# Transformer layer: layer norm, squared causal attention, top-2 expert feed-forward

A Trainium2 kernel in raw Bass, and a series of changes to it. Each change is traced through the code, then its result is given.

The kernel normalizes `x`, projects it to queries, keys, values and gate logits, and runs causal attention quad by quad, four heads at a time. It routes each row to two experts and adds both branches to the input. Here B = 4, T = 1024 and C = 128, so TB = 8, NQ = 16, NH = 24 and MID = 7. Every engine has its own instruction stream with runtime loops, and scores pass through PSUM banks into rings of eight `U` and eight `W` buffers. Only explicitly counted semaphores order the engines and the DMAs; stores of attention results count on `s_out` and `y_out`, one pair per quad parity.

## The inputs

The reference program's inputs, by name, type and shape:

~~~text
L0_attn_x: float32 [4, 1024, 128]
L0_attn_W_attn: float32 [128, 384]
L0_attn_b_attn: float32 [384]
L0_attn_W_proj: float32 [128, 128]
L0_attn_b_proj: float32 [128]
L0_attn_score_gain: float32 []
L0_ffn_gate_w: float32 [128, 8]
L0_ffn_gate_b: float32 [8]
L0_ffn_w1: float32 [8, 128, 256]
L0_ffn_b1: float32 [8, 256]
L0_ffn_w2: float32 [8, 128, 256]
L0_ffn_b2: float32 [8, 256]
L0_ffn_wg: float32 [8, 256, 256]
L0_ffn_bg: float32 [8, 256]
L0_ffn_w3: float32 [8, 256, 128]
L0_ffn_b3: float32 [8, 128]
~~~

## The kernel

This version passes the check below. Parts that the changes do not touch are left out, as marked.

~~~python
from contextlib import ExitStack
import concourse.bass as bass
from concourse import mybir
F32 = mybir.dt.float32
BF16 = mybir.dt.bfloat16
I32 = mybir.dt.int32
ALU = mybir.AluOpType
ACT = mybir.ActivationFunctionType
AX = mybir.AxisListType.X
P = 128
LN_EPS = 1e-5
SMALL = 1e-6
HUGE = 1e30
TINY = 1e-37
HALF = 512
TERMS = ((0, 3, 0), (3, 5, 1), (5, 6, 2))
NK = 6
VW = 10
SUM_R, SUM_U = 8, 9
def wait(engine, semaphore, value):
    if isinstance(value, int) and value <= 0:
        return
    engine.wait_ge(semaphore, value)
def layer_kernel(nc, x, w_attn, b_attn, w_proj, b_proj, score_gain, gate_w, gate_b,
                 w1, b1, w2, b2, wg, bg, w3, b3, out):
    B, T, C = x.shape
    E, _, F = w1.shape
    H = 16
    D = C // H
    N = B * T
    NT = N // P
    TB = T // P
    assert C == P and D == 8 and F == 2 * P
    TOPK = 2
    NX = -(-(N * TOPK + E * (P - 1)) // P)
    NX += -NX % 4
    XW = C + 2
    NQ = B * H // 4
    CH = T // HALF
    STEPS = [(c, j) for c in range(CH) for j in range(TB) if P * j < HALF * (c + 1)]
    NS = len(STEPS)
    NH = 2 * NS
    LOW = [max(0, P * j - HALF * c) for c, j in STEPS]
    DIAG = [P * j >= HALF * c for c, j in STEPS]
    ND = 2 * sum(DIAG)
    masks_to = lambda y: y // NH * ND + sum(DIAG[z // 2] for z in range(y % NH + 1))
    PIECES, MCOLS = [], TB - 1
# ... lines 48 to 63 left out
    NP = len(PIECES)
    ENDS = [max(k for k in range(NS) if STEPS[k][0] == c) for c in range(CH)]
    LAST = [2 * max(k for k in range(NS) if STEPS[k][0] == c) + 1 for c in range(CH)]
    PLAN = ["V", "VA", "V", "VA", "V", "VA", "VA", "VA", "", "V", "", "", "V", "", "", "",
            "V", "VA", "V", "VA", "V", "VA", "VA", "VA"]
    PIECE_OF = [(h, e) for h in range(NH) for e in PLAN[h]]
    assert len(PIECE_OF) == NP
    R_POOL = {1, 3, 5, 7, 8, 10, 12, 14, 17, 19, 21, 23}
    RLAG, AVLAG = 2, 5
    NU, NW = 8, 8
    NSLOT, NPB = 5, 2
    QUAD_SLOTS = -(-4 * NS // NSLOT) * NSLOT
    slot_of = lambda n: n % (4 * NS) % NSLOT
    def slot_free(n):
        q, k = divmod(n, 4 * NS)
        v = q * QUAD_SLOTS + k - NSLOT
        return v // QUAD_SLOTS * 4 * NS + min(v % QUAD_SLOTS + 1, 4 * NS)
    def pieces_done(m, engine):
        q, k = divmod(m, NP)
        return q * sum(e == engine for _, e in PIECE_OF) + sum(e == engine for _, e in PIECE_OF[:k + 1])
    NE = B - 1
    MID = NQ // 2 - 1
    def by_pool(i, y):
        if isinstance(i, int) and (i == 0 and y < POOL_FROM or i > 0 and y < 0):
            return False
        return y % NH in R_POOL
    POOL_FROM = 2 * NH - 8
    DRAIN = ((0, 1), (2, 3), (4, 5))
    ROUTE_M, ROUTE_PLACES, ROUTE_STEPS = 13, 30, 33
    ctx = ExitStack()
    with ctx:
        def sb(name, shape, dt=F32):
            return ctx.enter_context(nc.sbuf_tensor(name, shape, dt))
        def sem(name):
            return ctx.enter_context(nc.semaphore(name))
        def dram(name, shape, dt=F32):
            return nc.dram_tensor(name, shape, dt, kind="Internal").ap()
# ... lines 101 to 138 left out
        w12, wgs, w3s, b12, bgs, b3s = [weights.enter_context(nc.sbuf_tensor(name, shape, F32)) for name, shape in (
# ... lines 140 to 143 left out
        x_t, xnT_all = [weights.enter_context(nc.sbuf_tensor(name, shape, F32)) for name, shape in (
            ("x_t", [P, NT, C]), ("xnT_all", [P, B, T]))]
        qkf = x_t[:, :, :].rearrange("p n c -> p (n c)").rearrange("p (a s t) -> p a s t", a=2, s=2)
        xnb = [weights.enter_context(nc.sbuf_tensor(f"xnb{i}", [P, TB, C], F32)) for i in range(2)]
        xnT = [weights.enter_context(nc.sbuf_tensor(f"xnT{i}", [P, T], F32)) for i in range(2)]
        vb = [weights.enter_context(nc.sbuf_tensor(f"vb{i}", [P, 4, TB, 4, VW], F32)) for i in range(2)]
        rest = weights.enter_context(nc.sbuf_tensor("rest", [P, 2, T], F32))
        weights.close()
        gat = sb("gat", [P, 2, NT, C])
        mrow_l, sums_l, fw_l = sb("mrow_l", [P, 1, H, TB]), sb("sums_l", [P, 2, 1, P]), sb("fw_l", [P, 3, P])
        yT_l = sb("yT_l", [P, T])
        sb("rest_of_weights", [P, E * (7 * F + 3 * C) - 2 * NT * C - T - 6 * P])
        xt = [xt4[:, i, :] for i in range(4)]
        bank = [ctx.enter_context(nc.psum_tensor(f"bank{i}", [P, 2, HALF], F32)) for i in range(4)]
        c_pool, c_vec = sem("constants_pool"), sem("constants_vec")
        w_in, w_ffn = sem("small_weights_in"), sem("ffn_weights_in")
        x_in, w_late = sem("x_in"), sem("late_weights_in")
        s_gain = sem("gain_sign")
        ln_v, ln_s = sem("ln_vector"), sem("ln_sqrt")
        xnb_ready, tr_done, xnT_ready = sem("xnb_ready"), sem("xn_transposed"), sem("xnT_ready")
        xnT_kept = sem("xnT_kept")
        q_mm, k_mm, v_mm, g_mm = sem("q_mm"), sem("k_mm"), sem("v_mm"), sem("gate_mm")
        qk_f = sem("qk_float_ready")
        v_ev, lg_ev, k_mean, m_mm = sem("v_evacuated"), sem("logits_evacuated"), sem("k_mean"), sem("k_mean_mm")
        part_a, part_v, part_p = sem("part_rounded"), sem("part_rest"), sem("last_part_rounded")
        part_out = [sem(f"parts_stored{b}") for b in range(B)]
# ... lines 170 to 189 left out
        B_POOL = 2
# ... lines 191 to 194 left out
        def tmp(name, shape, dt=F32):
            return phase.enter_context(nc.sbuf_tensor(name, shape, dt))
# ... lines 197 to 209 left out
        phase.enter_context(nc.sbuf_tensor("before_parts", [P, (NU + NW) * 2 * HALF - (B - 1) * 3 * T], F32))
        parts = tmp("parts", [P, B, 2, 3, T], BF16)
        phase.close()
        U = [tmp(f"U{i}", [P, 2, HALF]) for i in range(NU)]
        W = [tmp(f"W{i}", [P, 2, HALF]) for i in range(NW)]
# ... lines 215 to 218 left out
        QS = [tmp(f"QS{i}", [P, 2, T], BF16) for i in range(2)]
        KS = [tmp(f"KS{i}", [P, 4, T], BF16) for i in range(2)]
        VS = [tmp(f"VS{i}", [P, TB, 4, VW]) for i in range(2)]
# ... lines 222 to 242 left out
        def rows_of(ap, n):
            return ap.to_broadcast([P, n])
        score = lambda n: bank[slot_of(n) // 2][:, slot_of(n) % 2, :]
        piece = lambda m: bank[2 + m % NPB][:, 1, :]
        def piece_sums(engine, bs, to, quads):
            for e in "VA":
                engine.wait_ge(p_used[e], pieces_done(NP * quads - 1, e))
            by_n = msum[:, :, :, :].rearrange("p (b q) g n -> p n b (q g)", b=B)
            for n in range(TB):
                if n == TB - 1:
                    engine.memset(to[:, :, :, n], 0.0).then_inc(m_row, 1)
                elif TB - 1 + n < MCOLS:
                    engine.tensor_tensor(to[:, :, :, n], by_n[:, n, bs, :], by_n[:, TB - 1 + n, bs, :], ALU.add).then_inc(m_row, 1)
                else:
                    engine.tensor_copy(to[:, :, :, n], by_n[:, n, bs, :]).then_inc(m_row, 1)
        def rest_of(engine, b):
            for n in range(2):
                for s in (1, 0):
                    engine.wait_ge(part_a, 4 * b + 2 * n + 2 - s)
                    if n == 0:
                        wait(engine, part_p, 2 * b - s)
                    else:
                        engine.wait_ge(part_v, 4 * b + 2 - s)
                    engine.tensor_tensor(rest[:, s, :], rest[:, s, :] if n else qkf[:, b % 2, s, :],
                                         parts[:, b, s, n, :], ALU.subtract).then_inc(part_v, 1)
        def experts(engine, t):
            at = 4 * (t - 1) if not isinstance(t, int) or t else 0
            return nc.values_load_multi_w_load_instructions(
                te[0:1, at:at + 8] if isinstance(at, int) else te[0:1, bass.ds(at, 8)], engines=[engine],
                min_val=0, max_val=E - 1, skip_runtime_bounds_check_because="te is a minimum with E - 1")[1]
        block = ctx.enter_context(nc.Block())
        @block.sync
        def _(sp):
            for b in range(B):
                wait(sp, x_in, 16 * b)
                sp.dma_start(x_t[:, b * TB:(b + 1) * TB, :], x_v[:, b * TB:(b + 1) * TB, :]).then_inc(x_in, 16)
            sp.wait_ge(c_pool, 13)
            empty_rows = xs_d.rearrange("(k four p) c -> p k four c", four=4, p=P)
            for k in range(4):
                sp.dma_start(empty_rows[:, :, k, :], xt4[:, k:k + 1, :].to_broadcast([P, NX // 4, XW])).then_inc(z_out, 16)
            with sp.Fori(0, B // 2) as i:
                for par in range(2):
                    sp.wait_ge(v_ev, i * 2 + par + 3)
                    for hq in range(4):
                        sp.dma_start(v_d[i * 8 + par * 4 + hq].rearrange("p t n -> p (t n)"),
                                     vb[par][:, hq].rearrange("p t g n -> p (t g n)")).then_inc(v_out[par], 16)
            def load_quad(q, par):
                for r in range(2):
                    rows = slice(64 * r, 64 * r + NK * D)
                    sp.dma_start(QS[par][rows, :, :], qk_q[0, q, r]).then_inc(qk_in[par], 16)
                    sp.dma_start(KS[par][rows, r::2, :], qk_q[1, q, r]).then_inc(qk_in[par], 16)
                sp.dma_start(VS[par][:, :, :, :].rearrange("p t g n -> p t (g n)"), v_d[q]).then_inc(qk_in[par], 16)
            def store_quad(q, i, par):
                sp.wait_ge(acc_ev, (q + 1) * CH)
                for k, at in enumerate((SUM_R, SUM_U)):
                    sp.dma_start(s_q[q, k], yq[par][at::32, :, :].rearrange("g c n -> g (c n)")).then_inc(s_out[par], 16)
                for g in range(4):
                    sp.dma_start(y_d[q * 4 + g], yq[par][32 * g:32 * g + D, :, :].rearrange("p c n -> p (c n)"),
                                 ).then_inc(y_out[par], 16)
            for b in range(B):
                for s in (1, 0):
                    sp.wait_ge(part_p, 2 * b + 2 - s)
                    for k, to, part in TERMS:
                        some = parts[:, b, 1, 0:to - k, :] if s else \
                            parts[:, b, 0, part:part + 1, :].to_broadcast([P, to - k, T])
                        sp.dma_start(qk_d[s, b * P:(b + 1) * P, k:to, :], some).then_inc(part_out[b], 16)
                if b == 1:
                    for par in range(2):
                        sp.wait_ge(v_out[par], 64 * (B // 2) + 1)
                    sp.wait_ge(part_out[0], 96)
                    sp.wait_ge(c_vec, 10)
                    load_quad(0, 0)
            load_quad(1, 1)
            for b in range(B):
                sp.wait_ge(part_out[b], 96)
            for to, w in ((w12[:, :, 0:F], w1), (w12[:, :, F:2 * F], w2)):
                sp.dma_start(to, w.rearrange("e c n -> c e n")).then_inc(w_ffn, 16)
            for e in range(E):
                sp.dma_start(wgs[:, e, :, :], wg[e].rearrange("(k p) n -> p k n", p=P)).then_inc(w_ffn, 16)
                sp.dma_start(w3s[:, e, :, :], w3[e].rearrange("(k p) n -> p k n", p=P)).then_inc(w_ffn, 16)
            for to, v, n in ((b12[:, :, 0:F], b1, F), (b12[:, :, F:2 * F], b2, F), (bgs[:, :, :], bg, F), (b3s[:, :, :], b3, C)):
                sp.dma_start(to, v.rearrange("(a e) n -> a e n", a=1).to_broadcast([P, E, n])).then_inc(w_ffn, 16)
            def next_quad(i, par):
                store_quad(i * 2 + par, i, par)
                sp.wait_ge(u_used, i * (2 * NH) + (par + 1) * NH)
                load_quad(i * 2 + (par + 2), par)
# ... lines 329 to 335 left out
            def ffn_sp(i, k):
                wait(sp, f["tx"], i - 3)
                sp.dma_start(xt[k][:, :], xs_t[i]).then_inc(fx[k], 16)
            for i in range(8):
                ffn_sp(i, i % 4)
            def load_y(b):
                sp.dma_start(yT[b][:, :], y_d[b * H:(b + 1) * H].rearrange("h d t -> (h d) t")).then_inc(y_in[b], 16)
            def ffn_tiles_sp(lo, hi):
                with sp.Fori(lo, hi) as t:
                    for k in range(4):
                        ffn_sp(t * 4 + k, k)
            sp.wait_ge(r_used, MID * 2 * NH)
            sp.wait_ge(u_used, MID * 2 * NH)
            for par in range(2):
                sp.wait_ge(s_out[par], 32 * (2 * NE))
                sp.wait_ge(y_out[par], 64 * (2 * NE))
            for k in range(2):
                sp.dma_start(sums[:, k, :, :], s_d[k, 0:NE * H].rearrange("(b h) (n t) -> (h n) b t", b=NE, t=P)).then_inc(sums_in, 16)
            store_quad(2 * MID - 1, MID - 1, 1)
            ffn_tiles_sp(2, 3)
            sp.dma_start(xr[:, :, :], x_v).then_inc(x_again, 16)
            ffn_tiles_sp(3, 4)
            for b in range(NE):
                load_y(b)
            ffn_tiles_sp(4, 7)
# ... lines 361 to 368 left out
            load_quad(NQ - 1, 1)
            for stored in fy:
                sp.wait_ge(stored, 16 * NX // 4)
            y_v = ys_d[0:TOPK * N].rearrange("(k t p) c -> p k t c", k=TOPK, p=P)
            for b in range(B):
                for k in range(TOPK):
                    tiles = slice(b * TB, (b + 1) * TB)
                    sp.dma_start(gat[:, k, tiles, :], y_v[:, k, tiles, :]).then_inc(gathered[b], 16)
            for par in range(2):
                sp.wait_ge(s_out[par], 32 * MID)
                sp.wait_ge(y_out[par], 64 * MID)
            h_in = 4 * (2 * MID - 4 * NE)
            for k in range(2):
                sp.dma_start(sums_l[0:h_in * TB, k, 0, :], s_d[k, NE * H:NE * H + h_in].rearrange("h (n t) -> (h n) t", t=P),
                             ).then_inc(sums_in, 16)
            sp.dma_start(yT_l[0:h_in * D, :], y_d[NE * H:NE * H + h_in].rearrange("h d t -> (h d) t")).then_inc(y_in[NE], 16)
            for par in range(2):
                sp.wait_ge(acc_ev, (2 * MID + par + 1) * CH)
                rows = slice((h_in + 4 * par) * TB, (h_in + 4 * par + 4) * TB)
                for k, at in enumerate((SUM_R, SUM_U)):
# ... lines 389 to 394 left out
            def store(lo, hi):
                sp.dma_start(out_v[:, lo:hi, :], xr[:, lo:hi, :]).then_inc(res_out, 16)
# ... lines 397 to 406 left out
        def _(pool):
            pool.memset(ident[:, :], 0.0).then_inc(c_pool, 1)
            pool.memset(tri[:, :], 0.0).then_inc(c_pool, 1)
            pool.memset(ones[:, :], 1.0).then_inc(c_pool, 1)
            pool.memset(sel[:, :, :], 0.0).then_inc(c_pool, 1)
            pool.memset(xt4[:, :, :], 0.0).then_inc(c_pool, 1)
            pool.wait_ge(c_pool, 5)
            pool.iota(xt4[:, :, C], [[P, 4]], base=N * TOPK, channel_multiplier=1,
                      allow_small_or_imprecise_dtypes=True).then_inc(c_pool, 1)
            pool.affine_select(out=ident[:, :], in_=ident[:, :], compare_op=ALU.not_equal, fill=1.0, base=0,
                               pattern=[[-1, P]], channel_multiplier=1).then_inc(c_pool, 1)
            pool.affine_select(out=tri[:, :], in_=ones[:, :], compare_op=ALU.is_gt, fill=0.0, base=0,
                               pattern=[[1, P]], channel_multiplier=-1).then_inc(c_pool, 1)
            pool.affine_select(out=causal[:, :], in_=ones[:, :], compare_op=ALU.is_ge, fill=0.0, base=0,
                               pattern=[[1, P]], channel_multiplier=-1).then_inc(c_pool, 1)
            pool.affine_select(out=sel[:, :, :].rearrange("p a (m d) -> p a m d", d=D),
                               in_=sel[:, :, :].rearrange("p a (m d) -> p a m d", d=D), compare_op=ALU.not_equal, fill=1.0,
                               base=0, pattern=[[-1, TB], [-TB, H], [0, D]], channel_multiplier=1).then_inc(c_pool, 1)
            pool.iota(iota8[:, :], [[1, E]], base=-E, channel_multiplier=0,
                      allow_small_or_imprecise_dtypes=True).then_inc(c_pool, 1)
            pool.iota(iota_t[:, :], [[P, NT]], base=0, channel_multiplier=0,
                      allow_small_or_imprecise_dtypes=True).then_inc(c_pool, 1)
            pool.iota(iota_x[:, :], [[1, NX + 4]], base=-1, channel_multiplier=0,
                      allow_small_or_imprecise_dtypes=True).then_inc(c_pool, 1)
            pool.wait_ge(c_pool, 13)
            rest_of(pool, 0)
            pool.wait_ge(z_out, 16 * 4)
            pool.wait_ge(route, ROUTE_STEPS)
            for k in range(TOPK):
                wait(pool, xs_out, 16 * k * NT)
                pool.iota(xn_row[:, :, C], [[P, NT]], base=k * N, channel_multiplier=1,
                          allow_small_or_imprecise_dtypes=True).then_inc(row_end, 1)
                pool.tensor_copy(xn_row[:, :, C + 1], prob[:, :, k]).then_inc(row_end, 1)
                pool.wait_ge(row_end, 2 * k + 2)
                for t in range(NT):
                    pool.indirect_dma_start(xs_d, bass.IndirectOffsetOnAxis(pos[:, k, t:t + 1], 0),
                                            xn_row[:, t, :], None).then_inc(xs_out, 16)
            def attention_pool(i, first, drain, start=0):
                for x in range(start, 2 * NH):
                    if not drain and DIAG[x % NH // 2]:
                        pool.wait_ge(w_done, i * (4 * NH) + 2 * (x + 1))
                        pool.tensor_tensor(W[x % NW][:, :, 0:P], W[x % NW][:, :, 0:P],
                                           causal[:, :].unsqueeze(1).to_broadcast([P, 2, P]),
                                           ALU.mult).then_inc(w_mask, 1)
                    y = x - 1
                    if (y < start and first) or (y >= 0 and drain) or not by_pool(i, y):
# ... lines 453 to 458 left out
                    pool.tensor_tensor(W[y % NW][:, :, 0:w], W[y % NW][:, :, 0:w], W[y % NW][:, :, 0:w],
                                       ALU.mult).then_inc(r_ready[y % NW], 1)
            pool.wait_ge(w_mask, masks_to(POOL_FROM - 1))
            attention_pool(0, True, False, POOL_FROM)
            with pool.Fori(1, MID) as i:
# ... lines 464 to 467 left out
            def x_and_bias(b):
                pool.wait_ge(x_again, 16)
                pool.wait_ge(w_late, 48)
                some = xr[:, b * TB:(b + 1) * TB, :]
                pool.tensor_tensor(some, some, bp[:, :].unsqueeze(1).to_broadcast([P, TB, C]), ALU.add).then_inc(res_x, 1)
            def times_scale(b):
                pool.wait_ge(y_in[b], 16)
                pool.wait_ge(sc_in[b], 16)
                pool.tensor_tensor(yT[b][:, :], yT[b][:, :], scale[b][:, :], ALU.mult).then_inc(yn_ready, 1)
# ... lines 477 to 492 left out
            for b in range(B_POOL):
                tiles = slice(b * TB, (b + 1) * TB)
                pool.wait_ge(gathered[b], 16 * TOPK)
                for k in range(TOPK):
                    wait(pool, res_p, b * TOPK + k)
                    pool.tensor_tensor(xr[:, tiles, :], xr[:, tiles, :], gat[:, k, tiles, :], ALU.add).then_inc(res_p, 1)
        @block.scalar
        def _(act):
# ... lines 501 to 504 left out
            act.dma_start(wgate[:, :], gate_w).then_inc(w_in, 16)
            act.dma_start(bgate[:, :], rows_of(row(gate_b), E)).then_inc(w_late, 16)
            act.dma_start(wp[:, :], w_proj).then_inc(w_late, 16)
            act.dma_start(bp[:, :], rows_of(row(b_proj), C)).then_inc(w_late, 16)
            act.wait_ge(ln_v, 3 * B + 1)
            act.activation(lnw[:, 1, :], lnw[:, 0, :], ACT.Sqrt).then_inc(ln_s, 1)
            act.wait_ge(w_in, 16 * 5)
            act.activation(gsign[:, 0:1], gain[:, :], ACT.Sign).then_inc(s_gain, 1)
            act.activation(gsign[:, 1:2], gain[:, :], ACT.Abs).then_inc(s_gain, 1)
            act.wait_ge(s_gain, 1)
            act.activation(bq_s[:, :], bq[:, :], ACT.Copy, scale=gsign[:, 0:1]).then_inc(s_gain, 1)
            act.wait_ge(s_gain, 3)
            with act.Fori(0, B // 2) as i:
                for par in range(2):
                    act.wait_ge(ln_v, i * 2 + (3 * B + 8 + par))
                    act.copy(xnb[par][:, :, :], xn[:, bass.ds(i * 2 * TB + par * TB, TB), :]).then_inc(xnb_ready, 1)
                for par in range(2):
                    act.wait_ge(tr_done, i * 2 + par + 1)
                    act.activation(xnT[par][:, :], flat[par], ACT.Identity,
                                   accum_out=ksum[:, bass.ds(i * 2 + par, 1)]).then_inc(xnT_ready, 1)
                for par in range(2):
                    act.wait_ge(g_mm, i * 2 + par + 1)
                    act.copy(logit[:, bass.ds(i * 2 * TB + par * TB, TB), :].rearrange("p t e -> p (t e)"),
                             bank[par][:, 0, 0:TB * E]).then_inc(lg_ev, 1)
# ... lines 529 to 533 left out
            with act.Fori(0, B // 2) as i:
                for par in range(2):
                    act.wait_ge(m_mm, i * 2 + par + 1)
                    act.activation(k_off[:, par:par + 1], bank[2][:, 0, 0:1], ACT.Copy, scale=-1.0 / T).then_inc(k_mean, 1)
                    act.wait_ge(k_mm, i * 2 + par + 1)
                    act.wait_ge(k_mean, i * 2 + par + 1)
                    act.activation(qkf[:, par, 1, :], flat[0], ACT.Identity, bias=k_off[:, par:par + 1]).then_inc(qk_f, 1)
                    act.wait_ge(q_mm, i * 2 + par + 1)
                    act.activation(qkf[:, par, 0, :], flat[1], ACT.Identity,
# ... lines 543 to 554 left out
            def attention_act(i, first, drain, xs=range(2 * NH)):
                for x in xs:
                    par, h = divmod(x, NH)
                    if not drain:
                        w = HALF - LOW[h // 2]
                        wait(act, u_used, i * (2 * NH) + (x - NU + 1))
                        for r in range(2):
                            act.wait_ge(s_ready, i * (4 * NH) + (2 * x + r + 1))
# ... lines 563 to 580 left out
                        act.activation(W[y % NW][:, :, 0:w], W[y % NW][:, :, 0:w], ACT.Square,
                                       ).then_inc(r_ready[y % NW], 1)
                    z = x - AVLAG
                    if z % NH in LAST and not ((z < 0 and first) or (z >= 0 and drain)):
                        q = i * 2 + z // NH
                        act.wait_ge(u_used, i * (2 * NH) + (z + 1))
                        if isinstance(q, int) and q == 0:
                            act.wait_ge(part_out[B - 1], 96)
                        if not (isinstance(q, int) and q < 2):
                            act.wait_ge(y_out[z // NH % 2], 64 * (i + z // NH // 2))
                            act.wait_ge(s_out[z // NH % 2], 32 * (i + z // NH // 2))
                        act.copy(yq[z // NH % 2][:, STEPS[z % NH // 2][0], :], bank[3][:, 0, :]).then_inc(acc_ev, 1)
            def msum_at(q, g, col):
                return msum[:, q, g, col:col + 1] if isinstance(q, int) else msum[:, bass.ds(q, 1), g, col]
            attention_act(0, True, False)
            with act.Fori(1, MID) as i:
                attention_act(i, False, False)
            def ffn_act(i, par, lo, hi):
                o = 1 - par
                if lo >= 0 and hi > 0:
                    act.wait_ge(f["tx"], i + 1)
                    wait(act, f["mx"], i - 1)
                    act.copy(xT[par][:, :], bank[0][:, 0, 0:P]).then_inc(f["cx"], 1)
                if lo >= 2 and hi > -2:
                    act.wait_ge(f["tz"], i - 1)
                    wait(act, f["mg"], i - 3)
                    act.copy(zT[par][:, :, :].rearrange("p a n -> p (a n)"), bank[1][:, 0, 0:F]).then_inc(f["cz"], 1)
                if lo >= 3 and hi > -3:
                    act.wait_ge(f["bg"], i - 2)
                    wait(act, f["ts"], i - 4)
                    act.activation(sg[o][:, :], gb[o][:, :], ACT.Silu).then_inc(f["sl"], 1)
                if lo >= 4 and hi > -4:
                    act.wait_ge(f["ts"], i - 3)
                    wait(act, f["my"], i - 5)
                    act.copy(sT[par][:, :, :].rearrange("p a n -> p (a n)"), bank[2][:, 0, 0:F]).then_inc(f["cs"], 1)
            for i in range(8):
# ... lines 617 to 649 left out
            def k_and_q(b):
                pe.wait_ge(xnT_kept, b + 1)
                for s, done in ((1, k_mm), (0, q_mm)):
                    pe.wait_ge(qk_f, b * 2 + 2 - s)
                    if s == 1:
                        pe.matmul(bank[2][:, 0, 0:1], wa[:, C:2 * C], ksum[:, bass.ds(b, 1)],
                                  start=True, stop=True).then_inc(m_mm, 1)
                    for c in range(CH):
                        last = pe.matmul(bank[1 - s][:, c, :], wa[:, s * C:(s + 1) * C],
                                         xnT_all[:, bass.ds(b, 1), c * HALF:(c + 1) * HALF].rearrange("p a t -> p (a t)"),
                                         start=True, stop=True)
                    last.then_inc(done, 1)
# ... lines 662 to 706 left out
            def average(y, src, of_u):
                c, j = STEPS[y % NH // 2]
                lo = LOW[y % NH // 2]
                for r in range(2):
                    g = y % 2 * 2 + r
                    last = pe.matmul(bank[3][32 * g:32 * g + VW, 0, lo:HALF],
                                     usel[:, :] if of_u else VS[y // NH % 2][:, j, g, :], src[:, r, 0:HALF - lo],
                                     start=(j == 0 and not of_u), stop=(y % NH // 2 in ENDS and of_u),
                                     skip_group_check=True)
                return last
# ... lines 717 to 772 left out
            def ffn_tiles_pe(lo, hi):
                with pe.Fori(lo, hi) as t:
                    es = experts(mybir.EngineType.PE, t)
                    for k in range(4):
                        ffn_pe(t * 4 + k, t, k, 9, 1, lambda back: es[k - back + 5])
# ... lines 778 to 815 left out
        def _(vec):
            vec.memset(usel[:, :], 0.0).then_inc(c_vec, 1)
            vec.memset(msum[:, :, :, :], 0.0).then_inc(c_vec, 1)
            for par in range(2):
                vec.memset(vb[par][:, :, :, :, :], 0.0).then_inc(c_vec, 1)
            vec.wait_ge(c_vec, 4)
            vec.memset(usel[:, SUM_U:SUM_U + 1], 1.0).then_inc(c_vec, 1)
            for par in range(2):
                vec.memset(vb[par][:, :, :, :, SUM_R], 1.0).then_inc(v_out[par], 1)
                vec.memset(gate_v[:, :], 0.0).then_inc(v_ev, 1)
                vec.wait_ge(v_ev, par + 1)
                vec.memset(rest[:, par, 0:1], 0.0).then_inc(qk_f, 1)
            with vec.Fori(0, B) as b:
                tile = lambda t: bass.ds(b * TB + t, 1)
                vec.wait_ge(x_in, b * 16 + 16)
                for t in range(TB):
                    last = vec.bn_stats(st[:, t, :], x_t[:, tile(t), :].rearrange("p a c -> p (a c)"))
                last.then_inc(ln_v, 1)
                vec.wait_ge(ln_v, b * 3 + 1)
                vec.memset(gate_v[:, :], 0.0)
                for t in range(TB):
                    last = vec.bn_aggr(mvb[:, t, :], st[:, t, :])
                last.then_inc(ln_v, 1)
                vec.wait_ge(ln_v, b * 3 + 2)
                vec.tensor_copy(mv[:, bass.ts(b, TB), :], mvb[:, :, :]).then_inc(ln_v, 1)
            vec.wait_ge(ln_v, 3 * B)
            vec.tensor_scalar(lnw[:, 0, :], mv[:, :, 1], LN_EPS, None, ALU.add).then_inc(ln_v, 1)
            vec.wait_ge(ln_s, 1)
            vec.reciprocal(lnw[:, 2, :], lnw[:, 1, :]).then_inc(ln_v, 1)
            vec.wait_ge(ln_v, 3 * B + 2)
            vec.tensor_tensor(lnw[:, 3, :], lnw[:, 0, :], lnw[:, 2, :], ALU.mult).then_inc(ln_v, 1)
            vec.wait_ge(ln_v, 3 * B + 3)
            vec.tensor_tensor(lnw[:, 4, :], lnw[:, 3, :], lnw[:, 1, :], ALU.add).then_inc(ln_v, 1)
            vec.wait_ge(ln_v, 3 * B + 4)
            vec.reciprocal(lnw[:, 2, :], lnw[:, 4, :]).then_inc(ln_v, 1)
            vec.wait_ge(ln_v, 3 * B + 5)
            vec.tensor_scalar(lnw[:, 3, :], lnw[:, 2, :], 2.0, None, ALU.mult).then_inc(ln_v, 1)
            vec.wait_ge(ln_v, 3 * B + 6)
            vec.tensor_scalar(lnw[:, 4, :], mv[:, :, 0], 1.0, None, ALU.mult).then_inc(ln_v, 1)
            vec.wait_ge(ln_v, 3 * B + 7)
            with vec.Fori(0, B) as b:
                for t in range(TB):
                    at = bass.ds(b * TB + t, 1)
                    last = vec.tensor_scalar(xn[:, at, :].rearrange("p a c -> p (a c)"),
                                             x_t[:, at, :].rearrange("p a c -> p (a c)"),
                                             lnw[:, 4, at], lnw[:, 3, at], ALU.subtract, ALU.mult)
                last.then_inc(ln_v, 1)
            for par in range(2):
                vec.memset(QS[par][:, :, :], 0.0).then_inc(c_vec, 1)
                vec.memset(KS[par][:, :, :], 0.0).then_inc(c_vec, 1)
            vec.memset(gate_v[:, :], 0.0).then_inc(c_vec, 1)
            vec.wait_ge(w_in, 16 * 5)
            with vec.Fori(0, B // 2) as i:
                for par in range(2):
                    vec.wait_ge(v_mm, i * 2 + par + 1)
                    vec.wait_ge(v_out[par], i * 64 + 1)
                    for hq in range(4):
                        heads = lambda ap: ap[:, :, hq * 4 * D:(hq + 1) * 4 * D].rearrange("p t (g d) -> p t g d", d=D)
                        last = vec.tensor_tensor(vb[par][:, hq, :, :, 0:D], heads(flat[2 + par].rearrange("p (t c) -> p t c", c=C)),
                                                 heads(v_bias), ALU.add)
                    last.then_inc(v_ev, 1)
            steps = [0]
            def chain(*instructions):
                steps[0] += 1
                instructions[-1].then_inc(route, 1)
                vec.wait_ge(route, steps[0])
            by_e = lambda v: v.unsqueeze(2).to_broadcast([P, NT, E])
            e_of = iota8[:, :].unsqueeze(1).to_broadcast([P, NT, E])
            vec.wait_ge(c_pool, 13)
            vec.wait_ge(lg_ev, B)
            vec.wait_ge(w_late, 48)
            chain(vec.tensor_tensor(logit[:, :, :], logit[:, :, :], bgate[:, :].unsqueeze(1).to_broadcast([P, NT, E]), ALU.add))
            chain(vec.tensor_reduce(rs[:, 0, :], logit[:, :, :], AX, ALU.max))
# ... lines 889 to 947 left out
                def mask(x):
                    if 0 <= x < masks and DIAG[x % NH // 2]:
                        vec.wait_ge(w_done, i * (4 * NH) + 2 * (x + 1))
                        vec.tensor_tensor(W[x % NW][:, :, 0:P], W[x % NW][:, :, 0:P],
                                          causal[:, :].unsqueeze(1).to_broadcast([P, 2, P]), ALU.mult).then_inc(w_mask, 1)
# ... lines 953 to 985 left out
            def ffn_vec(i, t, k, lo, hi, expert):
                par, o = k % 2, 1 - k % 2
                at_6 = bass.ds(i - 6, 1) if not isinstance(i, int) else slice(i - 6, i - 5)
                if lo >= 1 and hi > -1:
                    e = expert(1)
                    vec.wait_ge(f["mx"], i)
                    vec.tensor_tensor(xb[o][:, :], bank[0][:, 1, :], b12[:, bass.ds(e, 1), :].rearrange("p a n -> p (a n)"),
                                      ALU.add).then_inc(f["bx"], 1)
                    vec.wait_ge(f["bx"], i)
                    wait(vec, f["tz"], i - 2)
                    vec.tensor_tensor(zb[o][:, :], xb[o][:, 0:F], xb[o][:, F:2 * F], ALU.mult).then_inc(f["z"], 1)
                if lo >= 3 and hi > -3:
                    e = expert(3)
                    vec.wait_ge(f["mg"], i - 2)
                    wait(vec, f["sl"], i - 4)
                    vec.tensor_tensor(gb[o][:, :], bank[1][:, 1, 0:F], bgs[:, bass.ds(e, 1), :].rearrange("p a n -> p (a n)"),
                                      ALU.add).then_inc(f["bg"], 1)
                if lo >= 6:
                    vec.wait_ge(f["by"], i - 5)
                    vec.tensor_scalar(yb[k - 2][:, :], yb[k - 2][:, :], row_info[:, at_6, 1:2].rearrange("p a n -> p (a n)"), None,
                                      ALU.mult).then_inc(f["wy"], 1)
                    vec.tensor_copy(row_to[k - 2][:, :], row_info[:, at_6, 0:1].rearrange("p a n -> p (a n)")).then_inc(f["wy"], 1)
                if lo >= 5 and hi > -5:
                    e = expert(5)
                    vec.wait_ge(f["my"], i - 4)
                    wait(vec, fy[k - 1], (t + (k - 9) // 4 + 1) * 16)
                    vec.tensor_tensor(yb[k - 1][:, :], bank[2][:, 1, 0:C], b3s[:, bass.ds(e, 1), :].rearrange("p a n -> p (a n)"),
                                      ALU.add).then_inc(f["by"], 1)
# ... lines 1014 to 1016 left out
            def ffn_tiles_vec(lo, hi):
                with vec.Fori(lo, hi) as t:
                    es = experts(mybir.EngineType.DVE, t)
                    for k in range(4):
                        ffn_vec(t * 4 + k, t, k, 9, 1, lambda back: es[k - back + 5])
            def scales(at, ms, sums, fw):
                vec.tensor_tensor(fw[:, 1, :], sums[:, 1, :], ms, ALU.add).then_inc(fin_v, 1)
                vec.wait_ge(fin_v, at + 1)
                vec.tensor_scalar(fw[:, 2, :], fw[:, 1, :], 2.0 / T, SMALL, ALU.mult, ALU.add).then_inc(fin_v, 1)
                vec.wait_ge(fin_v, at + 2)
                vec.scalar_tensor_tensor(fw[:, 1, :], fw[:, 2, :], gsign[:, 3:4], fw[:, 2, :], ALU.mult, ALU.mult).then_inc(fin_v, 1)
                vec.wait_ge(fin_v, at + 3)
                vec.tensor_tensor(fw[:, 2, :], fw[:, 1, :], fw[:, 1, :], ALU.mult).then_inc(fin_v, 1)
                vec.wait_ge(fin_v, at + 4)
                vec.scalar_tensor_tensor(fw[:, 1, :], fw[:, 2, :], SMALL, sums[:, 0, :], ALU.mult, ALU.add).then_inc(fin_v, 1)
                vec.wait_ge(fin_v, at + 5)
                vec.tensor_scalar(fw[:, 2, :], fw[:, 1, :], TINY, None, ALU.max).then_inc(fin_v, 1)
                vec.wait_ge(fin_v, at + 6)
                vec.reciprocal(fw[:, 0, :], fw[:, 2, :]).then_inc(fin_v, 1)
            done = 2
            for b in range(NE):
                until = 4 + b
                ffn_tiles_vec(done, until)
                done = until
                vec.wait_ge(sums_in, 16 * 2)
                vec.wait_ge(ms_t, 1)
                scales(7 * b, bank[3][:, 1, b * P:(b + 1) * P], sums[:, :, b, :], fw[:, :, b * P:(b + 1) * P])
            for b in range(NE):
                until = 14 + 2 * b
# ... lines 1046 to 1056 left out
            for k in range(TOPK):
                for b in range(B_POOL, B):
                    vec.wait_ge(res_x, B)
                    vec.wait_ge(gathered[b], 16 * TOPK)
                    wait(vec, res_v, (B - B_POOL) * k)
                    tiles = slice(b * TB, (b + 1) * TB)
                    vec.tensor_tensor(xr[:, tiles, :], xr[:, tiles, :], gat[:, k, tiles, :], ALU.add).then_inc(res_v, 1)
# ... lines 1064 to 1076 left out
_INS = ["L0_attn_x", "L0_attn_W_attn", "L0_attn_b_attn", "L0_attn_W_proj", "L0_attn_b_proj", "L0_attn_score_gain",
        "L0_ffn_gate_w", "L0_ffn_gate_b", "L0_ffn_w1", "L0_ffn_b1", "L0_ffn_w2", "L0_ffn_b2", "L0_ffn_wg",
        "L0_ffn_bg", "L0_ffn_w3", "L0_ffn_b3"]
def kernel(**inputs):
# ... lines 1081 to 1085 left out
    for name in _INS:
# ... lines 1087 to 1090 left out
        args.append(nc.dram_tensor("in_" + name, a.shape, mybir.dt.from_np(a.dtype), kind="ExternalInput").ap())
    shape = np.asarray(inputs["L0_attn_x"]).shape
    args.append(nc.dram_tensor("out", shape, F32, kind="ExternalOutput").ap())
# ... lines 1094 to 1097 left out
~~~

## The check

Each version is built for the chip and then run in the instruction-level simulator with its race detector on. The run must end, and the outputs must be finite and agree with the reference within bounds. A version can fail by a data race (a PSUM bank conflict among them), a semaphore race, a deadlock, NaN or inf, wrong values, a read of memory that it has not written, or a refusal by the build. The simulator fills memory that was never written with NaN and refuses most reads of bytes that still belong to an earlier tile.

## Change 1, to the kernel above

~~~diff
--- before.py
+++ after.py
@@ -375,8 +375,8 @@
                     tiles = slice(b * TB, (b + 1) * TB)
                     sp.dma_start(gat[:, k, tiles, :], y_v[:, k, tiles, :]).then_inc(gathered[b], 16)
             for par in range(2):
-                sp.wait_ge(s_out[par], 32 * MID)
-                sp.wait_ge(y_out[par], 64 * MID)
+                sp.wait_ge(s_out[par], 32 * MID + par)
+                sp.wait_ge(y_out[par], 64 * MID + par)
             h_in = 4 * (2 * MID - 4 * NE)
             for k in range(2):
                 sp.dma_start(sums_l[0:h_in * TB, k, 0, :], s_d[k, NE * H:NE * H + h_in].rearrange("h (n t) -> (h n) t", t=P),
@@ -587,8 +587,8 @@
                         if isinstance(q, int) and q == 0:
                             act.wait_ge(part_out[B - 1], 96)
                         if not (isinstance(q, int) and q < 2):
-                            act.wait_ge(y_out[z // NH % 2], 64 * (i + z // NH // 2))
-                            act.wait_ge(s_out[z // NH % 2], 32 * (i + z // NH // 2))
+                            act.wait_ge(y_out[z // NH % 2], 64 * (i + z // NH // 2) + z // NH % 2)
+                            act.wait_ge(s_out[z // NH % 2], 32 * (i + z // NH // 2) + z // NH % 2)
                         act.copy(yq[z // NH % 2][:, STEPS[z % NH // 2][0], :], bank[3][:, 0, :]).then_inc(acc_ev, 1)
             def msum_at(q, g, col):
                 return msum[:, q, g, col:col + 1] if isinstance(q, int) else msum[:, bass.ds(q, 1), g, col]
@@ -825,6 +825,8 @@
                 vec.memset(gate_v[:, :], 0.0).then_inc(v_ev, 1)
                 vec.wait_ge(v_ev, par + 1)
                 vec.memset(rest[:, par, 0:1], 0.0).then_inc(qk_f, 1)
+            for n, stored in enumerate((y_out, s_out)):
+                vec.memset(k_off[:, n:n + 1], 0.0).then_inc(stored[1], 1)
             with vec.Fori(0, B) as b:
                 tile = lambda t: bass.ds(b * TB + t, 1)
                 vec.wait_ge(x_in, b * 16 + 16)
@@ -1033,7 +1035,10 @@
                 vec.tensor_scalar(fw[:, 2, :], fw[:, 1, :], TINY, None, ALU.max).then_inc(fin_v, 1)
                 vec.wait_ge(fin_v, at + 6)
                 vec.reciprocal(fw[:, 0, :], fw[:, 2, :]).then_inc(fin_v, 1)
-            done = 2
+            es = experts(mybir.EngineType.DVE, 2)
+            for k in range(4):
+                ffn_vec(8 + k, 2, k, 9, 1, lambda back: es[k - back + 5])
+            done = 3
             for b in range(NE):
                 until = 4 + b
                 ffn_tiles_vec(done, until)
~~~

Vector memsets on `k_off` now add one to `y_out[1]` and `s_out[1]`, `attention_act` and the late sync waits count it, and vector's FFN trip t = 2 is written out ahead of its loop. Two things are to be checked: whether every wait on `y_out[1]` and `s_out[1]` still implies that all the counted stores have landed, and whether the unrolled `ffn_vec` calls keep the loop's experts and counts.

The memsets give `y_out[1]` and `s_out[1]` one each; every `store_quad` adds 64 and 32. For quad 2i+1 scalar waits for 64i + 1 and 32i + 1: the i earlier odd quads plus the memset. That quad's own stores start behind `acc_ev`, after this copy. For parity 1 the late waits ask for 7 * 32 + 1 = 225 and 449, the totals of quads 1, 3, ..., 13 and the memset.

The earlier sync waits still ask for 192 and 384, one below 193 and 385. They stand behind `sp.wait_ge(u_used, MID * 2 * NH)`, 336 uses. Scalar handles the scores of x = 47 at i = 6, which the last use needs, after its own waits for 193 and 385 at x = 36 (z = 31). The six odd quads have landed by then, so every wait holds.

With t = 2, `experts` reads `te[0:1, 4:12]`, the loop's own slice. `i` is 8 + k, and lo and hi stay 9 and 1. Only a wait for 0, on `fy[k - 1]` at k = 0, is dropped. `done = 3` starts the loop at t = 3, so each trip counts once.

Verdict: it passes the check.

Result: the version passed the check.

## Change 2, on top of change 1

~~~diff
--- before.py
+++ after.py
@@ -347,8 +347,8 @@
             sp.wait_ge(r_used, MID * 2 * NH)
             sp.wait_ge(u_used, MID * 2 * NH)
             for par in range(2):
-                sp.wait_ge(s_out[par], 32 * (2 * NE))
-                sp.wait_ge(y_out[par], 64 * (2 * NE))
+                sp.wait_ge(s_out[par], 32 * (2 * NE) + par)
+                sp.wait_ge(y_out[par], 64 * (2 * NE) + par)
             for k in range(2):
                 sp.dma_start(sums[:, k, :, :], s_d[k, 0:NE * H].rearrange("(b h) (n t) -> (h n) b t", b=NE, t=P)).then_inc(sums_in, 16)
             store_quad(2 * MID - 1, MID - 1, 1)
~~~

The sync engine's waits on `s_out[par]` and `y_out[par]` ahead of the `sums` loads now ask for `par` more. Two things are to be checked: whether the stores issued before those waits can bring both semaphores to the new values, and whether passing them means that all rows of `s_d` and `y_d` read into `sums` and by `load_y` have landed.

At i = 6 two of scalar's yq copies are the first to wait for these totals: z = 7 for `s_out[0]` at 192 and `y_out[0]` at 384, z = 31 for `s_out[1]` at 193 and `y_out[1]` at 385. Both stand in scalar's stream ahead of its scores for x = 47. Sync, just before the changed lines, waits for `u_used` at MID * 2 * NH = 336, which counts the use of x = 47. All four values are therefore already reached when sync arrives, and the new waits cannot park it.

`sums` reads heads 0 to 47 of `s_d`, and `load_y` the same heads of `y_d`: quads 0 to 11, six of each parity. The odd ones give 1 + 6 * 32 = 193 and 1 + 6 * 64 = 385, the memset included; quad 13's stores are issued only after these waits. The even ones give 192 and 384. Quad 12 adds to the same pair, but its stores wait for `acc_ev` at 26, behind scalar's wait for those totals. Each value is a full sum of finished stores, so all rows read have landed.

Verdict: it passes the check.

Result: the version passed the check.

## Change 3, on top of change 2

~~~diff
--- before.py
+++ after.py
@@ -375,8 +375,8 @@
                     tiles = slice(b * TB, (b + 1) * TB)
                     sp.dma_start(gat[:, k, tiles, :], y_v[:, k, tiles, :]).then_inc(gathered[b], 16)
             for par in range(2):
-                sp.wait_ge(s_out[par], 32 * MID + par)
-                sp.wait_ge(y_out[par], 64 * MID + par)
+                sp.wait_ge(s_out[par], 32 * MID)
+                sp.wait_ge(y_out[par], 64 * MID)
             h_in = 4 * (2 * MID - 4 * NE)
             for k in range(2):
                 sp.dma_start(sums_l[0:h_in * TB, k, 0, :], s_d[k, NE * H:NE * H + h_in].rearrange("h (n t) -> (h n) t", t=P),
~~~

The sync engine's waits on `s_out[par]` and `y_out[par]` ahead of the `sums_l` and `yT_l` loads now ask for `32 * MID` and `64 * MID` for both parities. Two things are to be checked: whether those counts imply that every `s_d` and `y_d` row then loaded has landed, and whether these waits agree with everything that increments `s_out[1]` and `y_out[1]`.

`NE * H` is 48 and `h_in` is 8, so the loads take heads 48 to 55 of `s_d` and `y_d`: quads 12 and 13. For parity 0 the stores of quads 0, 2, ..., 12 sum to 7 * 32 = 224 and 7 * 64 = 448, exactly the counts asked. For parity 1 the stores of quads 1, 3, ..., 13 sum to the same, but vector's memsets have put one more on each semaphore, so the totals are 225 and 449.

Sync's earlier wait passed at 193 on `s_out[1]`. It then issued `store_quad(2 * MID - 1, MID - 1, 1)`, whose two sum stores add 32. The new wait is met with 31 of those 32. The Trainium skill's page "DMA: Bandwidth & Descriptors" says that each participating DMA engine posts its own increment after its data, and that an intermediate value does not tell which bytes have landed.

So `s_out[1]` can release sync while part of quad 13's sums is in flight, and the `sums_l` load reads those rows: a semaphore race. `y_out[1]`, waited on next, is short by one too.

Verdict: it fails with a semaphore race.

Result: the version failed with a semaphore race.

~~~text
SemaphoreRace: SP (I-569) waits for semaphore $157 sums_stored1 >= 224, which can be met part-way through SP (I-398) (incremented it to 209), SP (I-399) (incremented it to 225): on hardware the wait may pass before all of it has landed.
~~~

## Change 4, on top of change 2

~~~diff
--- before.py
+++ after.py
@@ -157,7 +157,8 @@
         bank = [ctx.enter_context(nc.psum_tensor(f"bank{i}", [P, 2, HALF], F32)) for i in range(4)]
         c_pool, c_vec = sem("constants_pool"), sem("constants_vec")
         w_in, w_ffn = sem("small_weights_in"), sem("ffn_weights_in")
-        x_in, w_late = sem("x_in"), sem("late_weights_in")
+        x_in, w_late = [sem("x_in0"), sem("x_in1")], sem("late_weights_in")
+        xn_ready = [sem("xn_ready_vec"), sem("xn_ready_pool")]
         s_gain = sem("gain_sign")
         ln_v, ln_s = sem("ln_vector"), sem("ln_sqrt")
         xnb_ready, tr_done, xnT_ready = sem("xnb_ready"), sem("xn_transposed"), sem("xnT_ready")
@@ -274,8 +275,8 @@
         @block.sync
         def _(sp):
             for b in range(B):
-                wait(sp, x_in, 16 * b)
-                sp.dma_start(x_t[:, b * TB:(b + 1) * TB, :], x_v[:, b * TB:(b + 1) * TB, :]).then_inc(x_in, 16)
+                wait(sp, x_in[b % 2], b // 2 * 16)
+                sp.dma_start(x_t[:, b * TB:(b + 1) * TB, :], x_v[:, b * TB:(b + 1) * TB, :]).then_inc(x_in[b % 2], 16)
             sp.wait_ge(c_pool, 13)
             empty_rows = xs_d.rearrange("(k four p) c -> p k four c", four=4, p=P)
             for k in range(4):
@@ -310,7 +311,7 @@
                     for par in range(2):
                         sp.wait_ge(v_out[par], 64 * (B // 2) + 1)
                     sp.wait_ge(part_out[0], 96)
-                    sp.wait_ge(c_vec, 10)
+                    sp.wait_ge(c_pool, 17)
                     load_quad(0, 0)
             load_quad(1, 1)
             for b in range(B):
@@ -429,6 +430,16 @@
             pool.iota(iota_x[:, :], [[1, NX + 4]], base=-1, channel_multiplier=0,
                       allow_small_or_imprecise_dtypes=True).then_inc(c_pool, 1)
             pool.wait_ge(c_pool, 13)
+            pool.wait_ge(ln_v, 3 * B + 7)
+            with pool.Fori(0, B // 2) as i:
+                at = bass.ds(i * 2 * TB + TB, TB)
+                of_row = lambda k: lnw[:, k, at].unsqueeze(2).to_broadcast([P, TB, C])
+                pool.tensor_tensor(xn[:, at, :], x_t[:, at, :], of_row(4), ALU.subtract).then_inc(xn_ready[1], 1)
+                pool.wait_ge(xn_ready[1], i * 2 + 1)
+                pool.tensor_tensor(xn[:, at, :], xn[:, at, :], of_row(3), ALU.mult).then_inc(xn_ready[1], 1)
+            for par in range(2):
+                pool.memset(QS[par][:, :, :], 0.0).then_inc(c_pool, 1)
+                pool.memset(KS[par][:, :, :], 0.0).then_inc(c_pool, 1)
             rest_of(pool, 0)
             pool.wait_ge(z_out, 16 * 4)
             pool.wait_ge(route, ROUTE_STEPS)
@@ -516,7 +527,7 @@
             act.wait_ge(s_gain, 3)
             with act.Fori(0, B // 2) as i:
                 for par in range(2):
-                    act.wait_ge(ln_v, i * 2 + (3 * B + 8 + par))
+                    act.wait_ge(xn_ready[par], i * (1 + par) + (1 + par))
                     act.copy(xnb[par][:, :, :], xn[:, bass.ds(i * 2 * TB + par * TB, TB), :]).then_inc(xnb_ready, 1)
                 for par in range(2):
                     act.wait_ge(tr_done, i * 2 + par + 1)
@@ -827,19 +838,20 @@
                 vec.memset(rest[:, par, 0:1], 0.0).then_inc(qk_f, 1)
             for n, stored in enumerate((y_out, s_out)):
                 vec.memset(k_off[:, n:n + 1], 0.0).then_inc(stored[1], 1)
-            with vec.Fori(0, B) as b:
-                tile = lambda t: bass.ds(b * TB + t, 1)
-                vec.wait_ge(x_in, b * 16 + 16)
-                for t in range(TB):
-                    last = vec.bn_stats(st[:, t, :], x_t[:, tile(t), :].rearrange("p a c -> p (a c)"))
-                last.then_inc(ln_v, 1)
-                vec.wait_ge(ln_v, b * 3 + 1)
-                vec.memset(gate_v[:, :], 0.0)
-                for t in range(TB):
-                    last = vec.bn_aggr(mvb[:, t, :], st[:, t, :])
-                last.then_inc(ln_v, 1)
-                vec.wait_ge(ln_v, b * 3 + 2)
-                vec.tensor_copy(mv[:, bass.ts(b, TB), :], mvb[:, :, :]).then_inc(ln_v, 1)
+            with vec.Fori(0, B // 2) as i:
+                for par in range(2):
+                    first = i * 2 * TB + par * TB
+                    vec.wait_ge(x_in[par], i * 16 + 16)
+                    for t in range(TB):
+                        last = vec.bn_stats(st[:, t, :], x_t[:, bass.ds(first + t, 1), :].rearrange("p a c -> p (a c)"))
+                    last.then_inc(ln_v, 1)
+                    vec.wait_ge(ln_v, i * 6 + 3 * par + 1)
+                    vec.memset(gate_v[:, :], 0.0)
+                    for t in range(TB):
+                        last = vec.bn_aggr(mvb[:, t, :], st[:, t, :])
+                    last.then_inc(ln_v, 1)
+                    vec.wait_ge(ln_v, i * 6 + 3 * par + 2)
+                    vec.tensor_copy(mv[:, bass.ds(first, TB), :], mvb[:, :, :]).then_inc(ln_v, 1)
             vec.wait_ge(ln_v, 3 * B)
             vec.tensor_scalar(lnw[:, 0, :], mv[:, :, 1], LN_EPS, None, ALU.add).then_inc(ln_v, 1)
             vec.wait_ge(ln_s, 1)
~~~

Input loads alternate over two `x_in` semaphores, GpSimd normalizes odd batches and zeroes `QS` and `KS`, and scalar waits on `xn_ready`; vector's own normalization loop and memsets stay as printed. Two things are to be checked: whether both `xn_ready` semaphores receive every increment that scalar's waits name, and whether all writes of `xn`, `QS` and `KS` by the two engines are ordered before their readers.

Scalar waits for `xn_ready[1]` at 2 and 4, and GpSimd adds two per trip over B // 2 = 2 trips, so that side is served. It waits for `xn_ready[0]` at 1 and 2. The name is new in this diff, and both its increments go to `xn_ready[1]`; vector's loop still increments `ln_v`. Scalar parks at its first `xn_ready[0]` wait for good, which alone would end in a deadlock.

Vector's loop still runs `vec.Fori(0, B)` and writes all 32 row tiles of `xn`, among them 8 to 15 and 24 to 31 of batches 1 and 3. GpSimd subtracts into and then multiplies the same tiles. Both start once `ln_v` reaches 3 * B + 7 = 19, and neither waits for the other. Vector's `tensor_scalar` into an odd batch is unordered against GpSimd's multiply there; falling between GpSimd's two passes, it would be scaled twice.

Parking scalar stops neither writer, while a deadlock shows only when nothing can move, so this data race on `xn` is met first. `QS` and `KS` are zeroed by both engines too, later in each stream.

Verdict: it fails with a data race.

Result: the version failed with a data race.

~~~text
RaceCondition: Single-core race (core 0)
WRITE(xn_row) without proper synchronization with prior op WRITE(xn_row) which is Pool instruction #20, but this WRITE is only synchronized with Pool instructions through #4.
Prior Instruction I-652 :  PL TensorTensor out=[dt.float32@xn_row_set:R[Pool_tmp_647][[4160, 128], [130, 8], [1, 128]]] in=[dt.float32@xn_row_set:R[Pool_tmp_647][[4160, 128], [130, 8], [1, 128]], dt.float32@lnw_set:R[Pool_tmp_657][[160, 128], [1, 8], [0, 128]]] op=AluOpType.mult  update:S[xn_ready_pool]++1
[cut]
~~~
